# A change to a kernel

A Trainium2 kernel in Tile. Each change is traced through the code before it is run; then its result is given, and at the end why.

## The inputs

From the reference program:

~~~python
kernel_name = 'mk_gnn_ffn_d4_gnn_r8_32a928'
~~~

The reference program's inputs, by name, type and shape:

~~~text
x: float32 [256, 768]
src: int32 [4096]
dst: int32 [4096]
edge_type_3: int32 [4096]
L0_gnn_query_embs: float32 [8, 64, 768]
L0_gnn_W_rel1: float32 [3, 768, 768]
L0_gnn_W_root1: float32 [768, 768]
L0_gnn_b1: float32 [768]
L0_gnn_W_rel2: float32 [3, 768, 768]
L0_gnn_W_root2: float32 [768, 768]
L0_gnn_b2: float32 [768]
L0_gnn_Wg: float32 [768, 1536]
L0_gnn_bg: float32 [768]
L0_gnn_Wq: float32 [768, 1536]
L0_gnn_bq: float32 [768]
L0_ffn_g1: float32 [768]
L0_ffn_b1: float32 [768]
L0_ffn_g2: float32 [768]
L0_ffn_b2: float32 [768]
L0_ffn_Wr: float32 [768]
L0_ffn_br: float32 []
L0_ffn_Wq: float32 [768, 768]
L0_ffn_bq: float32 [768]
L0_ffn_Wk: float32 [768, 768]
L0_ffn_bk: float32 [768]
L0_ffn_Wv: float32 [768, 768]
L0_ffn_bv: float32 [768]
L0_ffn_Wo: float32 [768, 768]
L0_ffn_bo: float32 [768]
L0_ffn_Wm: float32 [768, 768]
L0_ffn_bm: float32 [768]
L0_ffn_W1: float32 [768, 384]
L0_ffn_bf1: float32 [384]
L0_ffn_W2: float32 [384, 768]
L0_ffn_bf2: float32 [768]
L1_gnn_W1: float32 [768, 1024]
L1_gnn_a_src1: float32 [4, 256]
L1_gnn_a_dst1: float32 [4, 256]
L1_gnn_b1: float32 [1024]
L1_gnn_g1: float32 [1024]
L1_gnn_be1: float32 [1024]
L1_gnn_Wr1: float32 [768, 1024]
L1_gnn_br1: float32 [1024]
L1_gnn_W2: float32 [1024, 768]
L1_gnn_a_src2: float32 [1, 768]
L1_gnn_a_dst2: float32 [1, 768]
L1_gnn_b2: float32 [768]
L1_gnn_g2: float32 [768]
L1_gnn_be2: float32 [768]
L1_gnn_Wr2: float32 [1024, 768]
L1_gnn_br2: float32 [768]
L1_ffn_Wr: float32 [8, 768]
L1_ffn_Wi: float32 [8, 384, 768]
L1_ffn_bi: float32 [8, 384]
L1_ffn_Wo: float32 [8, 768, 384]
L1_ffn_bo: float32 [8, 768]
L2_gnn_W1: float32 [1024, 768]
L2_gnn_att_src1: float32 [8, 128]
L2_gnn_att_dst1: float32 [8, 128]
L2_gnn_b1: float32 [1024]
L2_gnn_W2: float32 [768, 1024]
L2_gnn_att_src2: float32 [1, 768]
L2_gnn_att_dst2: float32 [1, 768]
L2_gnn_b2: float32 [768]
L2_ffn_gate_w: float32 [8, 768]
L2_ffn_gate_b: float32 [8]
L2_ffn_W1: float32 [8, 768, 768]
L2_ffn_B1: float32 [8, 768]
L2_ffn_W3: float32 [8, 768, 768]
L2_ffn_B3: float32 [8, 768]
L2_ffn_W2: float32 [8, 384, 768]
L2_ffn_B2: float32 [8, 768]
L2_ffn_Ws1: float32 [768, 768]
L2_ffn_Bs1: float32 [768]
L2_ffn_Ws3: float32 [768, 768]
L2_ffn_Bs3: float32 [768]
L2_ffn_Ws2: float32 [384, 768]
L2_ffn_Bs2: float32 [768]
L3_gnn_W: float32 [64, 64]
L3_gnn_attn_l: float32 [1, 12, 64]
L3_gnn_attn_r: float32 [1, 12, 64]
L3_gnn_W_res: float32 [64, 64]
L3_ffn_W_qkv: float32 [2304, 768]
L3_ffn_b_qkv: float32 [2304]
L3_ffn_W_gate: float32 [8, 768]
L3_ffn_b_gate: float32 [8]
L3_ffn_A: float32 [8, 16, 768]
L3_ffn_B_lora: float32 [8, 2304, 16]
L3_ffn_W_proj: float32 [768, 768]
L3_ffn_b_proj: float32 [768]
~~~

## The kernel

This version passes the check below. Parts that the changes do not touch are left out, as marked.

~~~python
from contextlib import ExitStack
import concourse.bass as bass
import concourse.tile as tile
from concourse import mybir
from concourse._compat import with_exitstack
from concourse.masks import make_identity
F32 = mybir.dt.float32
BF16 = mybir.dt.bfloat16
F16 = mybir.dt.float16
I32 = mybir.dt.int32
AF = mybir.ActivationFunctionType
OP = mybir.AluOpType
# ... lines 13 to 15 left out
P = 128
N = 256
NC = 2
D = 768
KD = D // P
NE = 4096
NREL = 3
NB, LQ = 8, 64
# ... lines 24 to 35 left out
COL_AT = {}
# ... lines 37 to 41 left out
SMALL_AT = {}
# ... lines 43 to 47 left out
def graph_ffn_stack_kernel(ctx: ExitStack, tc: tile.TileContext, a: dict, out: bass.AP):
# ... lines 49 to 55 left out
    def one_bank(tag, name):
        return psum.tile([P, 512], F32, tag=tag, name=name, bufs=2 if tag == "al" else 1)
# ... lines 58 to 77 left out
    pin = tc.keep_in_program_order
    def mm_t(ps, w, lo, xT, kcs, start=True, stop=True, fixed=False):
# ... lines 80 to 100 left out
    def col(name, i):
        at = COL_AT[name] + i
# ... lines 103 to 163 left out
        ps = bank("ps_router")
# ... lines 165 to 171 left out
    def attention(pool, qT, kT, v, ctxT):
# ... lines 173 to 192 left out
        def mix(hp, pr):
            pt = pool.tile([P, 2, NC, N], F32, tag="at_pt", name="at_pt", bufs=2)
            for j in range(2):
                ps = bank("ps_pt").rearrange("p (k n) -> p k n", k=NC)
                for k in range(NC):
                    for c in range(NC):
                        nc.tensor.transpose(ps[:, k, c * P:(c + 1) * P], pr[:, j, c, k * P:(k + 1) * P], ident)
                (nc.vector.tensor_copy if j == 0 else nc.scalar.copy)(pt[:, j, :, :], ps)
            ps = bank("ps_ctx")[:, :N]
            for k in range(NC):
                for j in range(2):
                    h = 2 * hp + j
                    nc.tensor.matmul(ps[j * 64:(j + 1) * 64, :], v[:, k, h * 64:(h + 1) * 64], pt[:, j, k, :],
                                     start=k == 0, stop=k == NC - 1)
            nc.scalar.copy(ctxT[:, hp, :], ps)
        ahead = [weigh(0), weigh(1)]
        for hp in range(KD):
            mix(hp, ahead.pop(0))
            if hp + 2 < KD:
                ahead.append(weigh(hp + 2))
    def dots(pool, a2, xl, c, H, C, ws, heads):
        for h in heads:
            for w, r in enumerate(ws):
# ... lines 216 to 218 left out
    def gat(pool, xl, H, C, a2, cnt, neg, clamp, post, by_pair, ready=None, spread=None, fill=None, depth=6):
        heads = range(0, H, 2)
        units = [(h, d) for h in heads for d in range(NC)] if by_pair else [(h, d) for d in range(NC) for h in heads]
        w, half = min(2, H), H * C // 2
        wide = min(C, half)
        spreads, zs, rs, pts, tps, accs, due = {}, {}, {}, {}, {}, {}, []
        def source(h, d):
            if h in spreads:
                return
            if ready is not None:
                ready(h)
            spreads[h] = ps = one_bank("al", "ps_row").rearrange("p (k n) -> p k n", k=2)
            if spread is not None:
# ... lines 232 to 237 left out
        def summed(h, d):
            zs[h, d] = z = pool.tile([P, 2, N], F32, tag="gat_z", name="gat_z", bufs=depth)
            for j in range(w):
                pin(nc.scalar.activation(z[:, j, :], spreads[h][:, j, :], AF.Identity, bias=a2[:, 1, d, h + j:h + j + 1]))
        def leaky(h, d):
            z = zs[h, d]
            pin(nc.vector.scalar_tensor_tensor(z[:, :w], z[:, :w], 0.2, z[:, :w], op0=OP.mult, op1=OP.max))
        def least(h, d):
            z = zs[h, d]
# ... lines 247 to 251 left out
        def exps(h, d, m):
            for j in range(w):
                pin(nc.scalar.activation(zs[h, d][:, j, :], zs[h, d][:, j, :], AF.Exp, bias=m[:, j:j + 1], scale=-1.0))
        def counted(h, d):
            if d not in rs:
                rs[d] = st([P, H], f"gat_s{H}")
            z = zs[h, d]
# ... lines 259 to 261 left out
        def turn(h, d):
            tps[h, d] = ps = one_bank("sd" if units.index((h, d)) % 2 else "qy", "ps_pt").rearrange(
                "p (h s n) -> p h s n", h=2, s=NC)
            for j in range(w):
                for s in range(NC):
                    pin(nc.tensor.transpose(ps[:, j, s, :], zs[h, d][:, j, s * P:(s + 1) * P], ident))
        def keep(h, d):
            pts[h, d] = pt = pool.tile([P, 2, NC, P], F32, tag="gat_pt", name="gat_pt", bufs=3)
            pin(nc.scalar.copy(pt[:, :w], tps[h, d][:, :w]))
        def mix(h, d):
            if d not in accs:
                accs[d] = acc2("gat_acc")
            for lo in range(h * C, (h + w) * C, wide):
                i, at, j = lo // half, lo % half, lo // C - h
                for s in range(NC):
                    pin(nc.tensor.matmul(accs[d][:, i, at:at + wide], pts[h, d][:, j, s, :], xl[:, s, lo:lo + wide],
                                         start=s == 0, stop=s == NC - 1))
            if by_pair and (h + w) % (H // 2) == 0:
                due.append((d, range(h + w - H // 2, h + w)))
            elif not by_pair and h + w == H:
                due.append((d, range(H)))
# ... lines 283 to 288 left out
        for t in range(-3, n + 3):
# ... lines 290 to 306 left out
            if fill is not None:
                fill()
            if 0 <= t - 2 < n:
                mix(*units[t - 2])
        for args in due:
            settle(*args)
    def scaled(dst, acc, r, C, H, hs, d, plus):
        half = H * C // 2
        if H == 1:
            pin(nc.vector.scalar_tensor_tensor(halves(dst[:, d, :]), acc[:, :, :half], r, halves(plus), op0=OP.mult, op1=OP.add))
            return
        for h in hs:
            i, at, s = h * C // half, h * C % half, slice(h * C, (h + 1) * C)
            pin(nc.vector.scalar_tensor_tensor(dst[:, d, s], acc[:, i, at:at + C], r[:, h:h + 1], plus[:, s],
                                               op0=OP.mult, op1=OP.add))
    def products(w, xT, kcs, m, put):
        h = m // 2
        for c in range(NC):
            acc = acc2("side_acc")
            for i in range(2):
                for k in range(kcs):
                    pin(nc.tensor.matmul(acc[:, i, :h], xT[:, k, c * P:(c + 1) * P], w(k, i * h, (i + 1) * h),
                                         start=k == 0, stop=k == kcs - 1))
                    yield
            put(c, acc[:, :, :h])
    held = ctx.enter_context(tc.tile_pool(name="keep", bufs=1, space=bass.MemoryType.DRAM))
    def bias_store(pool, name, n, w):
        at, m = COL_AT[name], w * 8 * n
        ps = bank("ps_b")
        nc.tensor.transpose(ps[:m, :P], cols[:, at:at + m], ident)
        turned = pool.tile([m, P], F32, name=f"b_turned{n}")
        nc.vector.tensor_copy(turned, ps[:m, :P])
        stored = held.tile([m, P], F32, name=f"{name}_stored")
        nc.gpsimd.dma_start(stored, turned)
        return stored
    def bias_load(pool, out, stored, n, w):
# ... lines 343 to 345 left out
        for g in range(3):
            for i in range(w):
                nc.gpsimd.dma_start(full[g * 32:g * 32 + 8, i, :].rearrange("e (i f) -> e i f", i=n),
                                    stored[i * 8 * n:(i + 1) * 8 * n, :].rearrange("(e i) f -> e i f", e=8))
# ... lines 350 to 358 left out
    relT = rel_ctx.enter_context(tc.tile_pool(name="relp", bufs=1)).tile([P, NC, NREL, N], F32, name="relT")
    kept = held.tile([P, NC, N], F32, name="kept")
    dram = rel_ctx.enter_context(tc.tile_pool(name="dram", bufs=2, space=bass.MemoryType.DRAM))
    with tc.tile_pool(name="g0", bufs=1) as g0, tc.tile_pool(name="g0t", bufs=2) as g0t, \
            tc.tile_pool(name="g0s", bufs=3) as g0s, tc.tile_pool(name="g0w", bufs=5) as g0w:
        def wtile(name, shape):
            n = shape[0] * shape[1]
            return g0w.tile([P, 2048], F32, tag="z", name=name)[:, :n].rearrange("p (a b) -> p a b", a=shape[0])
        def feature_tile(name):
            return g0t.tile([P, KD, N], F32, tag="t", name=name)
        xn = wtile("xn", (NC, D))
        hT = feature_tile("xT")
        ahead = [spread_of(x, D, c) for c in range(NC)]
        for c in range(NC):
            norm(x, xn, D, c, spread=ahead[c])
            turn_chunk(xn, hT, KD, c)
        def z_of(w, hT, z, c, i, fixed=False):
            ps = acc2("ps_z")[:, 0, :384] if fixed else bank("ps_z")[:, :384]
            for k in range(KD):
                mm = nc.tensor.matmul(ps, hT[:, k, c * P:(c + 1) * P], w(k, i * 384, (i + 1) * 384),
                                      start=k == 0, stop=k == KD - 1)
                if fixed:
                    pin(mm)
            nc.scalar.copy(z[:, c, i * 384:(i + 1) * 384], ps)
        ws = [load_w(a["L0_gnn_W_rel1"][r], "w_rel") for r in range(NREL)]
# ... lines 384 to 390 left out
        zs = [wtile("z", (NC, D)) for _ in range(NREL)]
        pieces = [(r, c, i) for r in range(NREL) for c in range(NC) for i in range(2)]
        with tc.tile_pool(name="graph", bufs=1) as gp, tc.tile_pool(name="onehot", bufs=5) as oh:
            iota_i = gp.tile([P, NREL * N], I32, name="iota_i")
            nc.gpsimd.iota(iota_i, pattern=[[1, NREL * N]], base=0, channel_multiplier=0)
# ... lines 396 to 402 left out
            iota_h = gp.tile([P, NREL * N], F16, name="iota_h")
            nc.vector.tensor_copy(iota_h, iota_i)
            stored = {n: bias_store(gp, n, m, w) for n, m, w in (("L2_ffn_B1", 6, 2), ("L1_ffn_bi", 3, 1))}
            accs = [acc2(f"cnt_acc{s}") for s in range(NC)]
            last = NE // P - 1
            for e in range(NE // P):
                src1 = oh.tile([P, N], BF16, name="src1")
                nc.vector.tensor_scalar(src1, iota_h[:, :N], idf[:, 0, e:e + 1], None, op0=OP.is_equal)
                key1 = oh.tile([P, NREL * N], BF16, name="key1")
                nc.vector.tensor_scalar(key1, iota_h, key[:, e:e + 1], None, op0=OP.is_equal)
                for s in range(NC):
                    for i in range(2):
                        nc.tensor.matmul(accs[s][:, i, :384], src1[:, s * P:(s + 1) * P], key1[:, i * 384:(i + 1) * 384],
                                         start=e == 0, stop=e == last)
                if e % 4 == 3:
                    r, c, i = pieces.pop(0)
                    z_of(ws[r], hT, zs[r], c, i)
            for s in range(NC):
                nc.vector.tensor_copy(halves(relT[:, s, :, :].rearrange("p r n -> p (r n)")), accs[s][:, :, :384])
# ... lines 422 to 424 left out
            for i in range(2):
                for s in range(NC):
                    nc.tensor.matmul(deg[:, i, :384], ones,
                                     relT[:, s, :, :].rearrange("p r n -> p (r n)")[:, i * 384:(i + 1) * 384],
                                     start=s == 0, stop=s == NC - 1)
            allT = gp.tile([P, NC, N], F32, name="allT")
            nc.vector.tensor_tensor(allT, relT[:, :, 0, :], relT[:, :, 1, :], OP.add)
            nc.vector.tensor_tensor(allT, allT, relT[:, :, 2, :], OP.add)
            rdeg = gp.tile([P, NREL, N], F32, name="rdeg")
            nc.vector.tensor_scalar(halves(rdeg.rearrange("p r n -> p (r n)")), deg[:, :, :384], 1.0, None, op0=OP.max)
            nc.vector.reciprocal(rdeg, rdeg)
            for s in range(NC):
                nc.vector.tensor_tensor(relT[:, s, :, :], relT[:, s, :, :], rdeg, OP.mult)
            for r, c, i in pieces:
                z_of(ws[r], hT, zs[r], c, i)
# ... lines 440 to 461 left out
        steps, pending = [0], []
        def later(n, *fns):
            pending.append((steps[0] + n, fns))
        def flush():
            due = [e for e in pending if e[0] <= steps[0]]
            pending[:] = [e for e in pending if e[0] > steps[0]]
            for _, fns in sorted(due, key=lambda e: e[0]):
                for fn in fns:
                    fn()
        def split3(ps, name, then):
            t = g0s.tile([P, 576], F32, tag="stg", name=name)
            parts = t.bitcast(BF16).rearrange("p (s d) -> p s d", s=3)
            later(0, lambda: pin(nc.scalar.copy(parts[:, 0, :], ps)))
            later(1, lambda: pin(nc.vector.tensor_tensor(ps, ps, parts[:, 0, :], OP.subtract)))
            later(6, lambda: pin(nc.scalar.copy(parts[:, 1, :], ps)))
            later(7, lambda: pin(nc.vector.tensor_tensor(parts[:, 2, :], ps, parts[:, 1, :], OP.subtract)))
            later(7, lambda: then(parts))
        def q_terms(w, c, i):
            fs = slice(i * 384, (i + 1) * 384)
            ps = side_bank("ps_qg")[:, :384]
            for k in range(KD):
                pin(nc.tensor.matmul(ps, qT[:, k, c * P:(c + 1) * P], w(k, i * 384, (i + 1) * 384),
                                     start=k == 0, stop=k == KD - 1))
                if k < KD - 1:
                    yield
# ... lines 487 to 494 left out
            yield
        def node_terms(w, hT, c, i):
            fs = slice(i * 384, (i + 1) * 384)
            ps = side_bank("ps_hg")[:, :384]
            for k in range(KD):
                pin(nc.tensor.matmul(ps, hT[:, k, c * P:(c + 1) * P], w(k, i * 384, (i + 1) * 384),
                                     start=k == 0, stop=k == KD - 1))
                if k < KD - 1:
                    yield
            def place(parts):
                rows = dram.tile([P, 3, 384], BF16, tag="rows", name="hg_rows")
# ... lines 506 to 515 left out
                        nc.sync.dma_start(gb[64 + s * 16:80 + s * 16, u, c * 4 + j0:(c + 1) * 4, fs], v[u, s][:, j0:, :])
            split3(ps, "hg", place)
            yield
        al_ps = {}
        def alpha_nodes(w, hT, c):
            al_ps[c] = [one_bank("al", "ps_alpha")[:, :384] for _ in range(2)]
            for i in range(2):
                for k in range(KD):
# ... lines 524 to 535 stand in the diff
                    pin(nc.tensor.matmul(al_ps[c][i], qiT[:, f, c * P:(c + 1) * P], w(f, i * 384, (i + 1) * 384),
                                         start=False, stop=f == KD - 1))
                    yield
        def blend(hT, qiT, nT, qy, c):
            cs = slice(c * P, (c + 1) * P)
            als = []
            def take():
# ... lines 543 to 549 stand in the diff
                at = 256 if c == 0 or t != 1 else 0
                th = qy[:, at:at + 256].rearrange("p (k n) -> p k n", k=2)
                old, new = hT[:, ks, cs], nT[:, ks, cs]
                sg = []
                def turn_up(t=t, th=th, ks=ks, sg=sg):
                    tag = "sd" if c == 0 or t == 0 else "al"
                    sg.append(one_bank(tag, "ps_blend")[:, :256].rearrange("p (k n) -> p k n", k=2))
                    for k in range(2):
                        o = t * 2 + k
                        pin(nc.tensor.transpose(sg[0][:, k, :], als[o // 3][:, (o % 3) * P:(o % 3 + 1) * P], ident))
                    pin(nc.scalar.activation(th, qiT[:, ks, cs], AF.Tanh))
                def weigh(t=t, th=th, old=old, new=new, sg=sg):
                    pin(nc.vector.tensor_tensor(new, th, old, OP.subtract))
# ... lines 563 to 571 stand in the diff
            return iter(())
        def residual(hT, c):
            while c == 0 and pending:
                yield
            for t in range(2):
                yield from pause(6)
                ps = one_bank("sd", "ps_h")[:, :384]
                for k in range(3):
                    pin(nc.tensor.transpose(ps[:, k * P:(k + 1) * P], hT[:, t * 3 + k, c * P:(c + 1) * P], ident))
                xs = x[:, c, t * 384:(t + 1) * 384]
                pin(nc.vector.tensor_tensor(xs, ps, xs, OP.add))
        def run(*gens):
            for g in gens:
                for _ in g:
                    steps[0] += 100
                    flush()
                steps[0] += 100
                flush()
# ... lines 590 to 597 stand in the diff
            gT = feature_tile("gT")
            for o in range(KD):
                ps = bank("ps_rgcn")[:, :N]
# ... lines 601 to 608 stand in the diff
            wb = load_w(a["L0_gnn_WqBT"], "w_qb")
            qiT = g0.tile([P, KD, N], F32, tag="qiT", name="qiT")
            nT = feature_tile("nT")
# ... lines 612 to 617 stand in the diff
                                 lambda: q_terms(w_gb, 2, 0), lambda: q_terms(w_gb, 3, 0),
# ... lines 619 to 625 stand in the diff
                beside = chained(lambda: node_terms(w_ga, gT, 1, 1), lambda: pause(10), lambda: alpha_nodes(wa, gT, 0),
                                 lambda: alpha_gates(wb, qiT, 0), lambda: blend(gT, qiT, nT, qy, 0),
                                 lambda: pause(3), lambda: alpha_nodes(wa, gT, 1), lambda: alpha_gates(wb, qiT, 1))
            def form(b, f):
                fs = slice(f * P, (f + 1) * P)
                g = wtile("gate", (NPB, LQ))
                for u in range(2):
                    acc = acc2("gate_acc")
                    for i in range(2):
                        pin(nc.tensor.matmul(acc[:, i, :], ga[:, b, fs], sela, start=True, stop=False))
# ... lines 636 to 641 stand in the diff
                return g
            def total(b, f, g):
                pin(nc.vector.tensor_reduce(qiT[:, f, b * NPB:(b + 1) * NPB], g, AX.X, OP.add))
                summed[b, f] = steps[0]
            half = NB // 2
            units = [(b, f) for b in range(half) for f in range(KD)]
            units += [(b, f) for f in range(KD) for b in range(half, NB)]
            waiting, before = [], None
            for n, (b, f) in enumerate(units):
                q = qT[:, f, b * LQ:(b + 1) * LQ]
                if n % 3 == 2:
                    at = (n // 3) % 4 * LQ
                    q_ps = qy[:, at:at + LQ]
                    pin(nc.scalar.copy(q_ps, q))
                g = form(b, f)
                if n % 3 != 2:
                    pin(nc.gpsimd.tensor_tensor(g, g, q[:, None, :].to_broadcast([P, NPB, LQ]), OP.mult))
                    waiting.append((b, f, g))
                    continue
                late, waiting = waiting, []
                if before is not None:
                    total(*before)
                total(*late[0])
                pin(nc.vector.tensor_tensor(g, g, q_ps[:, None, :].to_broadcast([P, NPB, LQ]), OP.mult))
# ... lines 666 to 680 stand in the diff
            blend(gT, qiT, nT, qy, 1)
# ... lines 682 to 688 stand in the diff
                run(residual(hT, 0), residual(hT, 1))
        gate_ctx.close()
    rel_ctx.close()
    rows = ctx.enter_context(tc.tile_pool(name="rows", bufs=5))
    masks = ctx.enter_context(tc.tile_pool(name="masks", bufs=1))
    cnt = masks.tile([P, NC, N], F32, name="cnt")
    nc.sync.dma_start(cnt, kept)
    neg = masks.tile([P, NC, N], F32, name="neg")
    cnt1 = masks.tile([P, NC, N], F32, name="cnt1")
    neg1 = masks.tile([P, NC, N], F32, name="neg1")
    def wide(name):
        return masks.tile([P, 2048], F32, tag="wide", name=name)
    def normed():
        return wide("xn")[:, :NC * D].rearrange("p (c d) -> p c d", c=NC)
# ... lines 703 to 707 left out
    with tc.tile_pool(name="f0", bufs=4) as f0, tc.tile_pool(name="f0t", bufs=5) as f0t, \
            tc.tile_pool(name="f0a", bufs=3) as f0a:
# ... lines 710 to 715 left out
        nT = tr("nT")
# ... lines 717 to 719 left out
        ahead = [spread_of(hs, D, c) for c in range(NC)]
        for c in range(NC):
            norm(hs, nrm, D, c, g_row, b_row, ahead[c])
            turn_chunk(nrm, nT, KD, c)
        before = f0a.tile([P, NC, N], F32, name="before", bufs=1)
# ... lines 725 to 728 left out
        ps = bank("ps_score")[:, :N]
        for k in range(KD):
            nc.tensor.matmul(ps, col("L0_ffn_Wr", k).to_broadcast([P, P]), nT[:, k, :], start=k == 0, stop=k == KD - 1)
        sc = f0a.tile([P, N], F32, name="sc", bufs=1)
        at = SMALL_AT["L0_ffn_br"]
        nc.scalar.activation(sc, ps, AF.Sigmoid, bias=smalls[:, at:at + 1])
# ... lines 735 to 755 left out
        ps = bank("ps_pool")
# ... lines 757 to 763 left out
        for dst, wn in ((aT, "L0_ffn_Wq"), (kT, "L0_ffn_Wk")):
            w = load_w(a[wn], "w_qk")
            for o in range(KD):
                ps = bank("ps_qk")[:, :N]
                mm_t(ps, w, o * P, nT, KD)
                if dst is aT:
# ... lines 770 to 775 left out
        for c in range(NC):
            acc = acc2("v_acc")
            mm_n(acc, w, nT, KD, c, D)
# ... lines 779 to 787 left out
        for f in range(KD):
            nc.vector.scalar_tensor_tensor(mT[:, f, :], sc, pooled[:, f:f + 1], nT[:, f, :], op0=OP.mult, op1=OP.add)
# ... lines 790 to 830 left out
    def plan(tiles):
        base, room, jump, more = [0] * 8, [0] * 8, [0] * 8, []
        for u, parts in enumerate(tiles):
            at = u * P
            for r, first, n in parts:
                if first == 0:
                    base[r] = at
                assert base[r] + first == at
                room[r] += n
                at += n
        for r in range(8):
            if room[r] < min(N, 2 * N // (r + 1)):
                jump[r] = (len(tiles) + len(more)) * P - room[r] - base[r]
                more.append(r)
        return base, room, jump, more
# ... lines 846 to 848 left out
        ps = bank("ps_pos")
# ... lines 850 to 875 left out
    def dispatch(pool, plan_t, mask, before, total, is_r):
# ... lines 877 to 902 left out
        places = tmp([P, NC, 2], "places")
        nc.vector.tensor_scalar(places[:, :, 0], ends[:, :, 0], 8192.0, None, op0=OP.add)
        nc.vector.tensor_scalar(places[:, :, 1], ends[:, :, 1], -8192.0, None, op0=OP.add)
        def rest(cw, first, n):
# ... lines 907 to 912 left out
            nc.vector.tensor_scalar(rel, places, float(first * P), None, op0=OP.subtract)
            mix = neg1.rearrange("p c (j n) -> p c j n", j=2)
            mixT = [cnt1[:, u, :] for u in range(n)]
            for u in range(n):
                for c in range(NC):
                    for j in range(2):
                        nc.vector.tensor_scalar(mix[:, c, j, :], count_up[:, u * P:(u + 1) * P], rel[:, c, j:j + 1],
                                                weights[:, c, j:j + 1], op0=OP.is_equal, op1=OP.mult)
                nc.vector.tensor_tensor(mix[:, :, 0, :], mix[:, :, 0, :], mix[:, :, 1, :], OP.add)
                ps = bank("ps_mix")[:, :N]
                for c in range(NC):
                    nc.tensor.transpose(ps[:, c * P:(c + 1) * P], mix[:, c, 0, :], ident)
                nc.scalar.copy(mixT[u], ps)
            kept = tmp([P, NC, 2], "row_kept")
            nc.vector.tensor_scalar(kept, rel, 0.0, None, op0=OP.is_lt)
            nc.vector.scalar_tensor_tensor(kept, rel, float(n * P), kept, op0=OP.is_ge, op1=OP.add)
            nc.vector.tensor_tensor(weights, weights, kept, OP.mult)
            rows = tmp([P, NC, 2], "rows", I32)
            nc.vector.tensor_tensor(rows, places, kept, OP.mult)
            return rows, weights, mixT
        is_e = tmp([72, 8], "is_e", BF16)
        t = tmp([72, 8, 8], "is_e8")
        nc.vector.tensor_tensor(t, is_r[:72], sel[:, None, :].to_broadcast([72, 8, 8]), OP.mult)
# ... lines 936 to 943 stand in the diff
                                        op0=OP.add, op1=OP.is_equal)
        ps = bank("ps_slot")
        for u in range(n):
            for q in range(4):
                pin(nc.tensor.matmul(ps[:, u:u + 1], hot[:, q, u * P:(u + 1) * P], token[:, q // 2:q // 2 + 1],
                                     start=q == 0, stop=q == 3))
        slots = pool.tile([P, n], I32, name=name)
        nc.vector.tensor_copy(slots, ps[:, :n])
        return slots
    def down_t(acc, gT, w, c, cwT, b):
        for i in range(2):
            for k in range(3):
                pin(nc.tensor.matmul(acc[:, i, :384], gT[:, k, c * P:(c + 1) * P], w(k, i * 384, (i + 1) * 384),
# ... lines 957 to 961 left out
    def tile_t(pool, xg, name):
        t = pool.tile([P, KD, P], F32, name=name)
        for k in range(0, KD, 3):
# ... lines 965 to 967 left out
            nc.scalar.copy(t[:, k:k + 3, :], ps)
        return t
    def first_rows(pool, places, name):
        at = pool.tile([P, NC, P], F32, name="first_at")
        for c in range(NC):
            nc.vector.tensor_scalar(at[:, c, :], count_up[:, :P], places[:, c, 0:1], None, op0=OP.is_equal)
            nc.vector.scalar_tensor_tensor(at[:, c, :], count_up[:, :P], places[:, c, 1:2], at[:, c, :],
                                           op0=OP.is_equal, op1=OP.add)
        t = pool.tile([P, KD, P], F32, name=name)
        for k in range(0, KD, 3):
            ps = bank("ps_xg")[:, :384].rearrange("p (k n) -> p k n", k=3)
            for j in range(3):
                for c in range(NC):
                    pin(nc.tensor.matmul(ps[:, j, :], xn[:, c, (k + j) * P:(k + j + 1) * P], at[:, c, :],
                                         start=c == 0, stop=c == NC - 1))
            nc.scalar.copy(t[:, k:k + 3, :], ps)
        return t
    def by_parts(ps, parts, xT, k, ws, lo, hi, start, stop):
        at = 0
        for r, _, n in parts:
            pin(nc.tensor.matmul(ps[at:at + n, :], xT[:, k, at:at + n], ws[r](k, lo, hi), start=start, stop=stop))
            at += n
    def down_tile(gT, ws, parts, y):
        for i in range(2):
            ps = bank("ps_y")[:, :384]
            for k in range(3):
                by_parts(ps, parts, gT, k, ws, i * 384, (i + 1) * 384, k == 0, k == 2)
            nc.scalar.copy(y[:, i * 384:(i + 1) * 384], ps)
# ... lines 996 to 1017 left out
    def pick(pool, is_e, parts):
        t = pool.tile([72, P], BF16, name="own")
        at = 0
        for r, _, n in parts:
            nc.vector.tensor_copy(t[:, at:at + n], is_e[:, r:r + 1].to_broadcast([72, n]))
            at += n
        return t
    def turned(pool, g):
        gT = pool.tile([P, 3, P], F32, name="g_turned")
        ps = bank("ps_g")[:, :384].rearrange("p (k n) -> p k n", k=3)
        for k in range(3):
            pin(nc.tensor.transpose(ps[:, k, :], g[:, k * P:(k + 1) * P], ident))
        nc.scalar.copy(gT, ps)
        return gT
    def finish(pool, to, gT, ws, parts):
        y = pool.tile([P, D], F32, tag="y", name="y")
        down_tile(gT, ws, parts, y)
        if to is not None:
            nc.scalar.dma_start(to, y)
        return y
    def nth(who, r):
        return nc.values_load(who[0:1, r:r + 1], [SP], min_val=0, max_val=7, **UNCHECKED)
# ... lines 1040 to 1047 stand in the diff
                    return
                loaded[key] = load()
                keys.append(key)
                at[0] += 1
        def done(*keys):
            freed.update(keys)
            pump()
        return loaded, pump, done
    TILES1 = [[(0, 0, 128)], [(0, 128, 64), (7, 0, 64)], *[[(r, 0, 128)] for r in range(1, 5)], [(5, 0, 64), (6, 0, 64)]]
    TILES2 = [[(0, 0, 128)], [(0, 128, 64), (7, 0, 64)], [(1, 0, 128)], [(3, 0, 64), (4, 0, 64)], [(2, 0, 128)],
              [(5, 0, 64), (6, 0, 64)]]
    MIXED = (2, 1)
    plans = [moe.tile([P, 3, 8], F32, name=f"plan{i}") for i in range(2)]
    results = [held.tile([len(t) + len(plan(t)[3]), P, D], F32, name=f"ys{i}") for i, t in enumerate((TILES1, TILES2))]
# ... lines 1062 to 1066 left out
    def constants(pool):
        zero = pool.tile([P, D], F32, name="zero")
        nc.gpsimd.memset(zero, 0.0)
        for i, tiles in enumerate((TILES1, TILES2)):
            more = results[i][len(tiles) - MIXED[i]:]
            nc.gpsimd.dma_start(more.rearrange("u p d -> p u d"), zero[:, None, :].to_broadcast([P, more.shape[0], D]))
# ... lines 1073 to 1093 left out
    with tc.tile_pool(name="g1", bufs=1) as g1, tc.tile_pool(name="g1a", bufs=2) as g1a:
        hc = 1024
        split = bias_load(g1, bi, stored["L1_ffn_bi"], 3, 1)
# ... lines 1097 to 1107 left out
        for c in range(NC):
            acc = acc2("xl_acc")
            mm_n(acc, w, h0T, KD, c, hc)
            for i in range(2):
                nc.scalar.copy(xl[:, c, i * 512:(i + 1) * 512], acc[:, i, :])
# ... lines 1113 to 1117 left out
        def put(c, acc):
            nc.scalar.copy(halves(r1[:, c, :]), acc)
            nc.gpsimd.tensor_tensor(r1[:, c, :], r1[:, c, :], br1, OP.add)
        side = products(wr, h0T, KD, hc, put)
        for _ in range(3):
            next(side)
        def fill():
            next(side, None)
        def post(d, hs, acc, rs):
            scaled(h1, acc, rs, 256, 4, hs, d, b1)
        gat(g1a, xl, 4, 256, a2, cnt1, neg1, OP.add, post, False, fill=fill, depth=5,
            ready=lambda h: dots(g1a, a2, xl, 1, 4, 256, (asrc, adst), (h, h + 1)))
        for _ in side:
            pass
        h1T = g1.tile([P, 8, N], F32, name="h1T")
        ahead = [spread_of(h1, hc, c) for c in range(NC)]
# ... lines 1134 to 1137 left out
        for c in range(NC):
            norm(h1, h1, hc, c, g_row, b_row, ahead[c])
            nc.vector.scalar_tensor_tensor(h1[:, c, :], h1[:, c, :], 0.0, r1[:, c, :], op0=OP.max, op1=OP.add)
        for c in range(NC):
# ... lines 1142 to 1144 left out
            nc.scalar.copy(halves(xl2[:, c, :]), acc[:, :, :384])
# ... lines 1146 to 1153 left out
        def put(c, acc):
            nc.vector.tensor_tensor(halves(x[:, c, :]), acc, halves(x[:, c, :]), OP.add)
        side = products(wr, h1T, 8, D, put)
        for _ in range(5):
            next(side)
        def fill():
            for _ in range(2):
                next(side, None)
# ... lines 1162 to 1165 left out
        gat(g1a, xl2, 1, D, a2, cnt1, neg1, OP.add, post, False, fill=fill, depth=5,
            ready=lambda h: dots(g1a, a2, xl2, 1, 1, D, (asrc, adst), (0,)))
        for _ in side:
# ... lines 1169 to 1177 left out
        ps = bank("ps_cw")
# ... lines 1179 to 1182 left out
    with tc.tile_pool(name="f1", bufs=1) as f1, tc.tile_pool(name="f1a", bufs=2) as f1a:
        table = held.tile([N, D], F32, name="table1")
        nc.gpsimd.dma_start(table.rearrange("(c p) d -> p c d", p=P), xn)
        xT = f1.tile([P, KD, N], F32, name="xT2")
        for c in range(NC):
            turn_chunk(xn, xT, KD, c)
        bo = f1.tile([8, D], F32, name="bo1")
        nc.gpsimd.dma_start(bo, a["L1_ffn_bo"])
        cw = router(xT, a["L1_ffn_WrT"])
        mask = rank_mask(cw, 8, 2, "mask8")
        before, total, is_r, who = ranked(f1, mask)
        def load(r, kind, pool=wpool, *ring):
            if kind == "wi":
                index[r] = nth(who, r)
            return load_piece(pool, a["L1_ffn_WiT" if kind == "wi" else "L1_ffn_WoT"][index[r]], kind, *ring)
# ... lines 1198 to 1203 stand in the diff
            return f1a.tile([P, D], F32, tag="rows", name=name, bufs=4)
        ys = results[0]
        def take(index):
            xg = gathered("xg")
            take_rows(xg, table, index)
            return xg
        def views(parts, kind):
            return {r: (lambda k, lo, hi, t=loaded[r, kind]: t[:, k, lo:hi]) for r, _, _ in parts}
        def up(xgT, parts, own):
            ps = acc2("up_acc")[:, 0, :384]
            pin(nc.tensor.matmul(ps, own, bi[:, 0, :], start=True, stop=False))
            ws = views(parts, "wi")
            for k in range(KD):
                by_parts(ps, parts, xgT, k, ws, 0, 384, False, k == KD - 1)
            g = f1a.tile([P, 384], F32, name="g1")
            nc.scalar.activation(g, ps, AF.Gelu)
            return g
        last_use = {}
        for u, parts in enumerate(TILES1):
            for r, _, _ in parts:
# ... lines 1224 to 1233 stand in the diff
                    loaded[r, kind] = load(r, kind, f1a, "more", 2)
# ... lines 1235 to 1243 stand in the diff
        cwT = weights_t(f1, cw, 8, "cwT1")
        end = len(TILES1) - 1
        last = None
        for u, parts in enumerate(TILES1):
            now = xgT
            if u < end:
                xg = take(slots1[:, u:u + 1])
            if u == 0:
                rows1, w1s, mixT = rest(cw, end - 1, 2)
            g = up(now, parts, pick(f1a, is_e, parts))
# ... lines 1254 to 1256 left out
            if last is not None:
                gT = turned(f1a, last)
            if u < end:
                xgT = tile_t(f1a, xg, "xgT")
            if last is not None:
                y = finish(f1a, ys[u - 1] if u < end else None, gT, views(TILES1[u - 1], "wo"), TILES1[u - 1])
                free(u - 1, "wo")
            last = g
        gT = turned(f1a, last)
# ... lines 1266 to 1273 left out
        xn = end_tiles(accs, finish(f1a, None, gT, views(parts, "wo"), parts), mixT[1])
    with tc.tile_pool(name="g2", bufs=1) as g2, tc.tile_pool(name="g2a", bufs=2) as g2a:
        hc = 1024
        split = bias_load(g2, b13, stored["L2_ffn_B1"], 6, 2)
# ... lines 1278 to 1284 left out
        for c in range(NC):
            acc = acc2("xl3_acc")
            mm_n(acc, w, xT, KD, c, hc)
            for i in range(2):
                nc.scalar.copy(xl[:, c, i * 512:(i + 1) * 512], acc[:, i, :])
# ... lines 1290 to 1306 left out
        for c in range(NC):
            acc = acc2("xl4_acc")
            mm_n(acc, w, h1T, 8, c, D)
            nc.scalar.copy(halves(xl2[:, c, :]), acc[:, :, :384])
# ... lines 1311 to 1326 left out
    def rows_of_heads():
        for i, n in enumerate(("L3_gnn_attn_l", "L3_gnn_attn_r")):
            r = row(n)
            for j in range(2):
                js = slice(j * 64, (j + 1) * 64)
                t = wide("of_row")[:, :KD * 64].rearrange("p (k o) -> p k o", k=KD)
                nc.vector.tensor_tensor(t[js], r.rearrange("p (k j o) -> p j k o", k=KD, j=2)[js, j], heads3[js, :, js], OP.mult)
                nc.vector.tensor_reduce(heads3[js, :, P + 2 * i + j], t[js], AX.X, OP.add)
    with tc.tile_pool(name="f2", bufs=1) as f2, tc.tile_pool(name="f2a", bufs=2) as f2a:
# ... lines 1336 to 1344 left out
        def up(o, w1, w3, xT, n, b1, b3, gT, between):
            p1, p3 = (bank(f"ps_e{i}")[:, :2 * n].rearrange("p (k n) -> p k n", k=2) for i in range(2))
            for ps, w in ((p1, w1), (p3, w3)):
                for j in range(2):
                    mm_t(ps[:, j, :], w, j * 384 + o * P, xT, KD, fixed=True)
                if ps is p1 and between is not None:
# ... lines 1351 to 1361 left out
            nc.vector.scalar_tensor_tensor(gT[:, o, :], h[:, 1, :], 1.0, h[:, 0, :], op0=OP.add, op1=OP.mult)
            nc.vector.tensor_tensor(gT[:, o, :], gT[:, o, :], sgm, OP.mult)
        ws = [load_w(a[n], "w_s") for n in ("L2_ffn_Ws1", "L2_ffn_Ws3")]
        gs = f2.tile([P, 3, N], F32, name="gs")
        def up_shared(o, between=None):
            up(o, *ws, xT, N, lambda i: col("L2_ffn_Bs1", i), lambda i: col("L2_ffn_Bs3", i), gs, between)
        softmax8(cw)
        normalize8(cw)
        at = SMALL_AT["L2_ffn_gate_b"]
        s8 = st([P, NC, 8], "s8")
        nc.vector.tensor_tensor(s8, cw, smalls[:, None, at:at + 8].to_broadcast([P, NC, 8]), OP.add)
        sg = st([P, NC, 4], "sg")
        nc.vector.tensor_reduce(sg, s8.rearrange("p c (g j) -> p c g j", g=4), AX.X, OP.add)
        gm = rank_mask(sg, 4, 2, "mask4")
# ... lines 1376 to 1386 left out
        who, places, is_e, over, rest = found[3:]
        index = {}
        def load(r, kind, ring=None):
# ... lines 1390 to 1398 left out
            if ring is not None:
                return load_piece(f2a, src, "w_down", "down", DOWN)
            return load_piece(wpool, src, "w_e")
        DOWN, pieces = 3, []
        for parts in TILES2:
            for kind in ("10", "11", "30", "31", "2"):
                for r, first, _ in parts:
                    if first == 0:
                        pieces.append(((r, kind), *(("d", DOWN) if kind == "2" else ("w", RING)),
                                       lambda r=r, kind=kind: load(r, kind)))
        pieces.append((("s", "2"), "w", RING, lambda: load("s", "2")))
        loaded, pump, done = stream(pieces, ["s0", "s1", "s2", "s3"])
        more = plan(TILES2)[3]
# ... lines 1412 to 1419 left out
        for u, parts in enumerate(TILES2):
            for r, _, _ in parts:
                last_use[r] = u
        def free(u, kind):
            done(*[(r, kind) for r, _, _ in TILES2[u] if last_use[r] == u])
        def views(parts, kind):
            if kind == "2":
                return {r: (lambda k, lo, hi, t=loaded[r, kind]: t[:, k, lo:hi]) for r, _, _ in parts}
            return {r: (lambda k, lo, hi, r=r: loaded[r, f"{kind}{k // 3}"][:, k % 3, lo:hi]) for r, _, _ in parts}
        def up_tile(acc, xgT, parts, n, own, ks, u=None):
# ... lines 1430 to 1432 left out
            ws = views(parts, "13"[n])
            for k in ks:
                for i in range(2):
                    by_parts(acc[:, i, :384], parts, xgT, k, ws, i * 384, (i + 1) * 384, False, k == KD - 1)
                if k % 3 == 2 and u is not None:
# ... lines 1438 to 1447 left out
        def first_factor(acc):
            h = f2a.tile([P, 2, 384], F32, tag="h2", name="h2")
            nc.scalar.copy(h, acc[:, :, :384])
            return h
        count = nc.values_load(over[0:1, 0:1], min_val=0, max_val=1, **UNCHECKED)
        with tc.If(count > 0, preferred_fallthrough_block=False):
            slots = find(f2, places, len(TILES2) * P, len(more), "slots2_more")
            for j, r in enumerate(more):
# ... lines 1456 to 1458 left out
                xgT = tile_t(f2a, take(slots[:, j:j + 1]), "xgT")
                for n in range(2):
                    acc = acc2("more_acc")
                    for h in range(2):
                        loaded[r, f"{'13'[n]}{h}"] = load(r, f"{'13'[n]}{h}", f2a)
                        up_tile(acc, xgT, parts, n, own, range(h * 3, h * 3 + 3))
                    if n == 0:
                        h2 = first_factor(acc)
                loaded[r, "2"] = load(r, "2")
                finish(f2a, ys[len(TILES2) + j], turned(f2a, gated(acc, h2)), views(parts, "2"), parts)
            index.clear()
        pump()
        up_shared(1)
        slots2 = find(f2, places, 0, len(TILES2), "slots2")
# ... lines 1473 to 1479 left out
        xgT = tile_t(f2a, xg, "xgT")
        last = None
        res3 = cnt1[:, 1, :P]
        for u, parts in enumerate(TILES2):
# ... lines 1484 to 1489 left out
            own, now = pick(f2a, is_e, parts), xgT
# ... lines 1491 to 1495 left out
            if last is not None:
                gT = turned(f2a, last)
            if u < end:
                xgT = tile_t(f2a, xg, "xgT")
            acc = acc2("up3_acc")
            up_tile(acc, now, parts, 1, own, range(3), u)
            if last is not None:
                finish(f2a, ys[u - 1], gT, views(TILES2[u - 1], "2"), TILES2[u - 1])
                free(u - 1, "2")
            up_tile(acc, now, parts, 1, own, range(3, 6), u)
            last = gated(acc, h)
# ... lines 1507 to 1509 left out
        for c in range(NC):
            accs.append(acc2("moe2_acc"))
            down_t(accs[c], gs, ws2, c, cwT, b2)
            if c == 0:
                gT = turned(f2a, last)
        xn = end_tiles(accs, finish(f2a, None, gT, views(parts, "2"), parts), mixT[0])
    with tc.tile_pool(name="g3", bufs=1) as g3, tc.tile_pool(name="g3a", bufs=2) as g3a:
# ... lines 1517 to 1522 left out
        def heads_of(c):
# ... lines 1524 to 1531 left out
            pin(nc.scalar.copy(ft[:, c, :].rearrange("p (i k f) -> p i k f", i=2, k=3), v[:, :, :, :P]))
        def residual_of(c):
# ... lines 1534 to 1537 left out
            pin(nc.scalar.copy(halves(res[:, c, :]), acc[:, :, :384]))
        heads_of(0)
        pieces = [(heads_of, 1), (residual_of, 0), (residual_of, 1)]
        def spread(h, w, ps):
# ... lines 1542 to 1544 left out
            for _ in range(2 if pieces else 0):
                if pieces:
                    of, c = pieces.pop(0)
# ... lines 1548 to 1558 left out
    with tc.tile_pool(name="f3", bufs=1) as f3, tc.tile_pool(name="f3a", bufs=3) as f3a:
# ... lines 1560 to 1562 left out
        wa = load_w(a["L3_ffn_AT"], "w_a")
# ... lines 1564 to 1566 left out
        at = SMALL_AT["L3_ffn_b_gate"]
        nc.vector.tensor_tensor(cw, cw, smalls[:, None, at:at + 8].to_broadcast([P, NC, 8]), OP.add)
# ... lines 1569 to 1574 left out
        ps = bank("ps_ad").rearrange("p (c n) -> p c n", c=4)
        for c in range(NC):
            for k in range(KD):
                nc.tensor.matmul(ps[:, c, :], xT[:, k, c * P:(c + 1) * P], wa(k, 0, P), start=k == 0, stop=k == KD - 1)
# ... lines 1579 to 1583 left out
        ps = bank("ps_adT")[:, :N]
# ... lines 1585 to 1679 left out
~~~

## The check

Each version is built for the chip and then run in the instruction-level simulator with its race detector on. The run must end, and the outputs must be finite and agree with the reference within bounds. A version can fail by a data race, a semaphore race, a deadlock, NaN or inf, wrong values, a read of memory that it has not written, or a refusal by the build. The simulator fills memory that was never written with NaN and refuses most reads of bytes that still belong to an earlier tile. Tile gives a tile its slot at its first write; tiles of one tag take their slots in the order in which the code first writes them, while other ready work may be reordered; a deadlock over slots is found when the kernel is built.

## Change 1, to the kernel above

~~~diff
--- before.py
+++ after.py
@@ -524,12 +524,31 @@
                     pin(nc.tensor.matmul(al_ps[c][i], hT[:, k, c * P:(c + 1) * P], w(k, i * 384, (i + 1) * 384),
                                          start=k == 0, stop=False))
                     yield
+        blended = set()
+        def z_beside(w, hT, c, i, put):
+            ps = one_bank("sd", "ps_z")[:, :384]
+            for k in range(KD):
+                while (c, k // 2) not in blended:
+                    yield
+                pin(nc.tensor.matmul(ps, hT[:, k, c * P:(c + 1) * P], w(k, i * 384, (i + 1) * 384),
+                                     start=k == 0, stop=k == KD - 1))
+                if k == KD - 1:
+                    later(1, lambda: put(i, ps))
+                yield
+        def put_here(z):
+            return lambda i, ps: pin(nc.scalar.copy(z[:, i * 3:(i + 1) * 3, :], ps.rearrange("p (o n) -> p o n", o=3)))
+        def put_away(stored):
+            def put(i, ps):
+                t = g0s.tile([P, 576], F32, tag="stg", name="z_half")[:, :384]
+                pin(nc.scalar.copy(t, ps))
+                nc.sync.dma_start(stored[i], t)
+            return put
         summed = {}
         def pause(n):
             for _ in range(n):
                 yield
-        def alpha_gates(w, qiT, c):
-            for f in range(KD):
+        def alpha_gates(w, qiT, c, first=0, last=KD):
+            for f in range(first, last):
                 while not all((b, f) in summed and steps[0] >= summed[b, f] + 5 for b in range(c * 4, c * 4 + 4)):
                     yield
                 for i in range(2):
@@ -543,7 +562,7 @@
                 for i in range(2):
                     als.append(g0s.tile([P, 576], F32, tag="stg", name="al")[:, :384])
                     pin(nc.scalar.copy(als[i], al_ps[c][i]))
-            first, gap = (3, 9) if c == 0 else (2, 1)
+            first, gap = ((2, 3) if layer == 0 else (3, 9)) if c == 0 else (2, 0)
             later(1, take)
             for t in range(3):
                 ks = slice(t * 2, t * 2 + 2)
@@ -563,9 +582,10 @@
                     for k in range(2):
                         pin(nc.scalar.activation(sg[0][:, k, :], sg[0][:, k, :], AF.Sigmoid,
                                                  bias=col("L0_gnn_bq", t * 2 + k)))
-                def mix(th=th, old=old, new=new, sg=sg):
+                def mix(th=th, old=old, new=new, sg=sg, t=t):
                     pin(nc.vector.tensor_tensor(th, sg[0], new, OP.mult))
                     pin(nc.vector.tensor_tensor(new, th, old, OP.add))
+                    blended.add((c, t))
                 later(first + gap * t, turn_up)
                 later(first + gap * t + (c == 0), weigh)
                 later(first + gap * t + 2 * (c == 0), mix)
@@ -590,8 +610,10 @@
         def chained(*makers):
             for make in makers:
                 yield from make()
+        z0 = None
         for layer in range(2):
             summed.clear()
+            blended.clear()
             bias = ("L0_gnn_b1", "L0_gnn_b2")[layer]
             if layer == 0:
                 run(q_terms(w_gb, 0, 0), q_terms(w_gb, 0, 1))
@@ -601,8 +623,8 @@
                 mm_t(ps, w_root, o * P, hT, KD, stop=False)
                 for r in range(NREL):
                     for s in range(NC):
-                        nc.tensor.matmul(ps, zs[r][:, s, o * P:(o + 1) * P], relT[:, s, r, :],
-                                         start=False, stop=r == NREL - 1 and s == NC - 1)
+                        z = zs[r][:, s, o * P:(o + 1) * P] if z0 is None or r or s else z0[:, o, :]
+                        nc.tensor.matmul(ps, z, relT[:, s, r, :], start=False, stop=r == NREL - 1 and s == NC - 1)
                 nc.scalar.activation(gT[:, o, :], ps, AF.Relu, bias=col(bias, o))
             run(node_terms(w_ga, gT, 0, 0), node_terms(w_ga, gT, 0, 1))
             wa = load_w(a["L0_gnn_WqAT"], "w_qa")
@@ -612,6 +634,7 @@
             qy = one_bank("qy", "ps_qy")
             if layer == 0:
                 ws = [load_w(a["L0_gnn_W_rel2"][r], "w_rel") for r in range(NREL)]
+                z0, z1 = qiT[:, :, :P], dram.tile([2, P, 384], F32, tag="z1", name="z1", bufs=1)
                 run(q_terms(w_gb, 1, 0))
                 side[0] = 0
                 beside = chained(lambda: q_terms(w_gb, 1, 1), lambda: node_terms(w_ga, gT, 1, 0),
@@ -619,7 +642,11 @@
                                  lambda: node_terms(w_ga, gT, 1, 1), lambda: q_terms(w_gb, 2, 1),
                                  lambda: q_terms(w_gb, 3, 1), lambda: pause(2), lambda: alpha_nodes(wa, gT, 0),
                                  lambda: alpha_gates(wb, qiT, 0), lambda: blend(gT, qiT, nT, qy, 0),
-                                 lambda: pause(3), lambda: alpha_nodes(wa, gT, 1), lambda: alpha_gates(wb, qiT, 1))
+                                 lambda: pause(2), lambda: alpha_nodes(wa, gT, 1),
+                                 lambda: z_beside(ws[0], nT, 0, 0, put_here(z0)), lambda: alpha_gates(wb, qiT, 1, 0, 1),
+                                 lambda: z_beside(ws[0], nT, 0, 1, put_here(z0)), lambda: alpha_gates(wb, qiT, 1, 1, 2),
+                                 lambda: z_beside(ws[1], nT, 0, 0, put_away(z1)), lambda: alpha_gates(wb, qiT, 1, 2, 3),
+                                 lambda: z_beside(ws[1], nT, 0, 1, put_away(z1)), lambda: alpha_gates(wb, qiT, 1, 3))
             else:
                 run(node_terms(w_ga, gT, 1, 0))
                 side[0] = 0
@@ -636,6 +663,8 @@
                         pin(nc.tensor.matmul(acc[:, i, :], gb[0:112, u, b, fs], selb[0:112, i], start=False, stop=True))
                     steps[0] += 1
                     next(beside, None)
+                    if layer == 0 and u and n >= half * KD - 2:
+                        next(beside, None)
                     flush()
                     pin(nc.scalar.activation(g[:, u * 16:(u + 1) * 16, :].rearrange("p n l -> p (n l)"),
                                              acc.rearrange("p a n -> p (a n)"), AF.Sigmoid, bias=bg[:, f:f + 1]))
@@ -666,15 +695,19 @@
                 total(b, f, g)
                 before = late[1]
             total(*before)
+            hT, more = nT, []
+            if layer == 0:
+                zs = [wtile("z", (NC, D)) for _ in range(NREL)]
+                more = [(2, 0, 1)] + [(r, 1, i) for r in range(NREL) for i in range(2)]
+                z_of(ws[2], hT, zs[2], 0, 0, True)
             for _ in beside:
                 steps[0] += 1
                 flush()
-            hT, more = nT, []
             if layer == 0:
+                for i in range(2):
+                    nc.sync.dma_start(zs[1][:, 0, i * 384:(i + 1) * 384], z1[i])
                 w_root = load_w(a["L0_gnn_W_root2"], "w_root")
                 w_ga = load_w(a["L0_gnn_WgAT"], "w_ga")
-                zs = [wtile("z", (NC, D)) for _ in range(NREL)]
-                more = [(r, c, i) for c in range(NC) for r in range(NREL) for i in range(2)]
             while pending:
                 steps[0] += 1
                 flush()
@@ -682,7 +715,7 @@
             while pending or more:
                 steps[0] += 1
                 flush()
-                if more:
+                if more and not pending:
                     r, c, i = more.pop(0)
                     z_of(ws[r], hT, zs[r], c, i, True)
             if layer == 1:
@@ -936,8 +969,8 @@
         with nc.allow_low_precision("sums of one 1 and seven 0"):
             nc.vector.tensor_reduce(is_e, t, AX.X, OP.add)
         return places, is_e, over, rest
-    def find(pool, places, first, n, name, home=None):
-        hot = (wide("hot") if home is None else home).bitcast(BF16).rearrange("p (q m) -> p q m", q=4)[:, :, :n * P]
+    def find(pool, places, first, n, name):
+        hot = wide("hot").bitcast(BF16).rearrange("p (q m) -> p q m", q=4)[:, :, :n * P]
         for c in range(NC):
             for j in range(2):
                 nc.vector.tensor_scalar(hot[:, c * 2 + j, :], count_up[:, :n * P], float(first), places[:, c, j:j + 1],
@@ -1040,8 +1073,8 @@
     def stream(pieces, held_by_others):
         loaded, freed, rings, at = {}, set(), {"w": [None] * (RING - len(held_by_others)) + held_by_others}, [0]
         freed.add(None)
-        def pump():
-            while at[0] < len(pieces):
+        def pump(upto=None):
+            while at[0] < len(pieces if upto is None else pieces[:upto]):
                 key, ring, bufs, load = pieces[at[0]]
                 keys = rings.setdefault(ring, [])
                 if len(keys) >= bufs and keys[len(keys) - bufs] not in freed:
@@ -1198,6 +1231,7 @@
         index = {}
         loaded, pump, done = stream([((r, kind), "w", RING, lambda r=r, kind=kind: load(r, kind)) for parts in TILES1
                                      for kind in ("wi", "wo") for r, first, _ in parts if first == 0], [])
+        pump(4)
         places, is_e, over, rest = dispatch(f1, plans[0], mask, before, total, is_r)
         more = plan(TILES1)[3]
         def gathered(name):
@@ -1224,10 +1258,12 @@
                 last_use[r] = u
         def free(u, kind):
             done(*[(r, kind) for r, _, _ in TILES1[u] if last_use[r] == u])
+        xgT = first_rows(f1, places, "first_xgT")
+        slots1 = find(f1, places, P, len(TILES1) - 1, "slots1")
         count = nc.values_load(over[0:1, 0:1], min_val=0, max_val=1, **UNCHECKED)
+        ahead = dict(loaded)
         with tc.If(count > 0, preferred_fallthrough_block=False):
-            slots = find(f1, places, len(TILES1) * P, len(more), "slots1_more",
-                         f1a.tile([P, 2048], F32, name="hot_more", bufs=1))
+            slots = find(f1, places, len(TILES1) * P, len(more), "slots1_more")
             for j, r in enumerate(more):
                 parts = [(r, 0, P)]
                 for kind in ("wi", "wo"):
@@ -1235,9 +1271,8 @@
                 g = up(tile_t(f1a, take(slots[:, j:j + 1]), "xgT"), parts, pick(f1a, is_e, parts))
                 finish(f1a, ys[len(TILES1) + j], turned(f1a, g), views(parts, "wo"), parts)
             index.clear()
+        loaded.update(ahead)
         pump()
-        xgT = first_rows(f1, places, "first_xgT")
-        slots1 = find(f1, places, P, len(TILES1) - 1, "slots1")
         softmax8(cw)
         nc.vector.tensor_tensor(cw, cw, mask, OP.mult)
         normalize8(cw)
~~~

### Trace

1. The hunks in order.
 - Hunk 1 adds `blended`, `z_beside` (PSUM tag "sd", one slot), `put_here` (writes a [P, 6, 128] view), and `put_away` (tag "stg", three slots, then DRAM). `alpha_gates` gains a range of f.
 - Hunk 2 sets blend timings (2, 3) for layer 0, c = 0, and (2, 0) for c = 1.
 - Hunk 3 records `blended` in `mix`.
 - Hunks 4 and 5 add `z0` and read it in layer 1 for r = 0, s = 0.
 - Hunks 6 and 7 make `z0 = qiT[:, :, :P]`, add DRAM tile `z1` and a longer chain.
 - Hunk 8 adds a second `next(beside)` for n >= 22.
 - Hunks 9 and 10 move `zs` and the `z_of` calls.
 - Hunk 11 drops `home` from `find`; hunk 12 adds `pump(upto)`.
 - Hunks 13 to 15 add `pump(4)`, move `first_rows` and `find` above the If, and add `ahead`.

2. Step count of the chain. The seven `q_terms`/`node_terms` give 6 yields each, so 42; `pause(2)` makes 44. Units n = 0..21 make exactly 44 nexts, at steps 1 to 44 counted from the loop's start. From n = 22 an odd step has one next and an even step two. `alpha_nodes(…, 0)` takes nexts 45 to 56, ending at step 52.

3. `alpha_gates(…, 0)`: f0 to f3 take nexts 57 to 64. f4 needs unit 22, which is totalled at n = 26 with steps 54, so it may go at 59. Next 65 (step 58) waits, 66 and 67 do f4, and 68 and 69 do f5. Next 70, at step 62, calls `blend`. It schedules take at 63; turn_up, weigh and mix at 64/65/66, 67/68/69 and 70/71/72.

4. Do `alpha_nodes(…, 1)` and `take` collide on "al"? `pause(2)` is used up by nexts 70 and 71, both at step 62. Next 72, at step 63, writes the new tile's first matmul before that step's `flush()` writes the take. "al" has two slots, both held by c = 0. The TensorE matmul therefore waits for the first of the two ScalarE copies written just after it. Those copies need only `al_ps[0]`, finished at step 60, and stg slots. ScalarE's earlier sigmoids need gate matmuls written earlier. No path from the copies leads back to the blocked matmul, so no cycle follows, provided pinning orders each engine's own stream. The body of that helper is not printed.

5. Can `z_beside` hold "sd" while `turn_up` needs it? That would be a true cycle: k = 2 waits for `blended` t = 1, whose `sg` is also "sd". `alpha_nodes(…, 1)` uses nexts 72 to 83, the last at step 70. `z_beside` writes k = 0 at next 84, step 71. The last c = 0 `turn_up` is in the flush of step 70, so all three `sg` tiles precede it. The order is right by one step.

6. That k = 0 matmul then waits for the weigh at 71 and mix at 72, written after it. These depend on the transposes of step 70 and on vector work fed by earlier gate matmuls. The gate matmuls of step 71 come before `next(beside)`; the mix at 72 precedes the sigmoid of that step's accumulator. The chain runs out without meeting the blocked matmul.

7. Remaining trips of "sd". k = 4 is next 88 at step 74, after mix t = 2 at 72. k = 5 is 89, also step 74, and the put is at 75. The gates of f0 are nexts 90 and 91; the second half starts at 92, step 76, after the put. It ends at 97 (step 80), put at 81. The third starts at 100 (step 82) and ends at 105, put 86. The fourth runs 108 to 113, put 91. Each put is written before the next holder. The gate units needed by f0 to f2 are summed early enough that no wait changes this.

8. Does `put_here` destroy live data in `qiT`? It writes columns 0:128. The gates of c = 0 ended at step 61 and the Tanh reads by step 70; the first put is 75. Later `total` calls write b >= 4, columns 128 upward, since NPB is 32. Layer 1's `z0[:, o, :]` is [128 nodes, 128 features] at feature chunk o, matching the reshaped halves. The new layer 1 `qiT` is first written after those matmuls.

9. `z1`: both puts occur by step 91. The loads into `zs[1][:, 0, …]` are written after `beside` drains, and the DRAM tile carries the dependence. The Trainium skill's DMA page says the same queue does not order two DMAs, so the completion wait is needed; Tile generates it from the tile accesses. The two `als` and one `z_half` fill three stg slots; the fourth tile reuses an `als` slot whose transposes ended by 70.

10. Is every part of `zs` written? z(0, c0) is in `z0`, z(1, c0) comes by DMA, z(2, c0) from the early `z_of` and `(2, 0, 1)`, and all c1 from `more`. The early `z_of` reads `nT` of c = 0, complete at 72, while the loop ends at 96. c1 pieces now wait for `not pending`, so every c = 1 mix precedes them.

11. Blend c = 1 with gap 0: entries fall at one due step, and the stable sort keeps turn_up, weigh, mix per t. Sharing qy columns between t = 0 and t = 2 is then in order.

12. `find` and `wide`. `xn` may live in the one-slot "wide" tag, so a `hot` written before `first_rows` would wait for reads of `xn` written after it, a possible slot deadlock. The change puts `first_rows` first, then both finds. The If's `find` only needs the first `hot` released by matmuls already written. `hot_more`, 8 KiB, goes, so space shrinks.

13. `pump(4)` loads (0, wi), (0, wo), (7, wi), (7, wo), complete pairs, so `index.clear()` strands no "wo" index. RING is unseen, but layer 2 subtracts four held entries from it, implying at least four. In the If, experts 0, 1, 2, 5, 6 overwrite `loaded`; `loaded.update(ahead)` restores 0 and 7, and later pieces are reloaded. `who` is ranked before the pump.

14. Weighing: no certain fault was found. The riskiest accesses are the "sd" and "al" takeovers of steps 4 to 6, closed by `turn_up` at 70 against k = 0 at 71 and by readers that never depend on the blocked matmul. Should pinning span engines, a slot deadlock would be the first failure. The forecast is a pass.

Verdict before the run: it passes the check (chance of passing: 67 in 100).

### Result

The version passed the check. It also gave the right result on a Trainium2 chip.

## Why change 1 passed

A near version produced NaN or inf:

~~~text
NonfiniteError: z1_809 has 49152 nan elements, 100%
~~~

From that version to this one:

~~~diff
--- before.py
+++ after.py
@@ -643,5 +643,5 @@
                                  lambda: q_terms(w_gb, 3, 1), lambda: pause(2), lambda: alpha_nodes(wa, gT, 0),
                                  lambda: alpha_gates(wb, qiT, 0), lambda: blend(gT, qiT, nT, qy, 0),
-                                 lambda: pause(3), lambda: alpha_nodes(wa, gT, 1),
+                                 lambda: pause(2), lambda: alpha_nodes(wa, gT, 1),
                                  lambda: z_beside(ws[0], nT, 0, 0, put_here(z0)), lambda: alpha_gates(wb, qiT, 1, 0, 1),
                                  lambda: z_beside(ws[0], nT, 0, 1, put_here(z0)), lambda: alpha_gates(wb, qiT, 1, 1, 2),
@@ -664,5 +664,5 @@
                     steps[0] += 1
                     next(beside, None)
-                    if layer == 0 and u and n >= half * KD + 6:
+                    if layer == 0 and u and n >= half * KD - 2:
                         next(beside, None)
                     flush()
@@ -699,6 +699,4 @@
             if layer == 0:
                 zs = [wtile("z", (NC, D)) for _ in range(NREL)]
-                for i in range(2):
-                    nc.sync.dma_start(zs[1][:, 0, i * 384:(i + 1) * 384], z1[i])
                 more = [(2, 0, 1)] + [(r, 1, i) for r in range(NREL) for i in range(2)]
                 z_of(ws[2], hT, zs[2], 0, 0, True)
@@ -707,4 +705,6 @@
                 flush()
             if layer == 0:
+                for i in range(2):
+                    nc.sync.dma_start(zs[1][:, 0, i * 384:(i + 1) * 384], z1[i])
                 w_root = load_w(a["L0_gnn_W_root2"], "w_root")
                 w_ga = load_w(a["L0_gnn_WgAT"], "w_ga")
~~~

The easiest place to break is the DRAM tile `z1`: `put_away` writes each half through `later(1, ...)`, and two loads fetch the halves into `zs[1]`. Tile orders accesses as the code traces them, so a load traced before its write reads unwritten bytes.

Recounted for the near version: the extra `next` starts at n = 30 and `pause(3)` adds one trip. The third `z_beside` ends at next 105, step 90, and `z1[0]` is put at 91. The fourth ends at next 113, step 96, the loop's last, so the put of `z1[1]` falls at 97, inside `for _ in beside`. The near version traces its loads before that drain. The message fits: 49152 = 128 × 384 is one half, all NaN, likely `z1[1]`; the message gives no index.

Here the loads stand after the drain, and `n >= half * KD - 2` with `pause(2)` brings the puts to 86 and 91. By the count either alone suffices (each alone not run). The rule comes from the code and the check: memory never written is NaN. On a chip the near version would likely read stale DRAM (not run).

The trace in hindsight. The forecast was right. Step 9 decided it: "both puts occur by step 91", with loads "written after `beside` drains". The step counts in steps 2 to 7 recount correctly but for one number: step 4 has `al_ps[0]` "finished at step 60", while its last matmul is next 69, at step 61, still before the take at 63. The rest stands: `blend` at 62, first `z_beside` matmul at next 84, step 71, puts at 75, 81, 86 and 91. Step 14 ranked "sd" and "al" riskiest; the near run broke at `z1`.

In step 13, "restores 0 and 7" is half wrong: the overflow list is 0, 1, 2, 5, 6, so 7 is never overwritten. Also there, "implying at least four" does not follow, since Python gives an empty list for a negative count; RING stayed a guess. The cross-engine pinning doubt of steps 4 and 14 rested on an unprinted helper; the pass shows no slot deadlock.

To carry over. When a write is deferred through a paced generator and a step queue, count the step at which its last piece is traced and check that the read of the same DRAM tile is traced after it, past any drain loop.
